# A change to a kernel

A Trainium2 kernel in Tile for eight cores. Each change is traced through the code before it is run; then its result is given, and at the end why.

## The inputs

From the reference program:

~~~python
kernel_name = 'mk_adaln_d1_jaxref_r8_68f77c'
~~~

The reference program's inputs, by name, type and shape, before any split over the cores:

~~~text
L0_attn_x: bfloat16 [16, 512, 128]
L0_attn_W_r: bfloat16 [128, 128]
L0_attn_b_r: bfloat16 [128]
L0_attn_W_k: bfloat16 [128, 128]
L0_attn_b_k: bfloat16 [128]
L0_attn_W_v: bfloat16 [128, 128]
L0_attn_b_v: bfloat16 [128]
L0_attn_W_td: bfloat16 [128, 128]
L0_attn_b_td: bfloat16 [128]
L0_attn_global_decay: bfloat16 [128]
L0_ffn_ln1_w: bfloat16 [128]
L0_ffn_c_attn_w: bfloat16 [128, 384]
L0_ffn_c_proj_w: bfloat16 [128, 128]
L0_ffn_ln2_w: bfloat16 [128]
L0_ffn_router_w: bfloat16 [128, 8]
L0_ffn_w1: bfloat16 [128, 2048]
L0_ffn_w2: bfloat16 [2048, 128]
L0_c: bfloat16 [16, 128]
L0_wmod: bfloat16 [128, 768]
~~~

## The kernel

This version passes the check below. Parts that the changes do not touch are left out, as marked.

~~~python
from contextlib import ExitStack, nullcontext
import concourse.bass as bass
from concourse import mybir
from concourse.masks import make_identity
F32 = mybir.dt.float32
F32R = mybir.dt.float32r
BF = mybir.dt.bfloat16
I32 = mybir.dt.int32
OP = mybir.AluOpType
AF = mybir.ActivationFunctionType
AX = mybir.AxisListType
ET = mybir.EngineType
NB = 2
T = 512
D = 128
L = 16
C = T // L
W = 64
SHIFT = 20.0
LN2C = 0.6931471805599453
LN20 = 2.995732273553991
SC = 24
SCL = 1.0 / (8.0 ** 0.5)
LIF_TOL2 = 1e-10
Z_LO, Z_HI = 1e-30, 1e30
def input_shard_spec():
    ax = ("core_a", "core_b", "hbm")
    return {"L0_attn_x": (ax, None, None), "L0_c": (ax, None)}
def kernel(tc, ins, outs):
    with ExitStack() as st:
        cp = st.enter_context(tc.sbuf_pool(name="const", bufs=1))
        wp = st.enter_context(tc.sbuf_pool(name="work", bufs=1))
        pp = st.enter_context(tc.psum_pool(name="ps", bufs=1))
        Kernel(tc, {k[3:]: v for k, v in ins.items()}, outs[0], cp, wp, pp).run()
def token_cols(i):
    t0 = 256 * (i // 2) + i % 2
    return slice(t0, t0 + 255, 2)
class Kernel:
    def __init__(self, tc, I, out, cp, wp, pp):
        self.tc, self.nc, self.I, self.out = tc, tc.nc, I, out
        self.cp, self.wp, self.pp = cp, wp, pp
        self.keep = {}
        self.u3e = {}
        self.phase, self.turn = 0, {}
        self.fill = lambda n=1: None
    def K(self, name, shape, dt=F32):
        if name not in self.keep:
            self.keep[name] = self.cp.tile(list(shape), dt, name=name)
        return self.keep[name]
    BANKS = ({"S": (0, 2), "Y": (4, 5), "A": (7,), "B": (6,)}, {"S": (0, 2, 4), "Y": (6,), "A": (7,), "B": (7,)})
    def psum(self, tag, name, shape, dt, n):
        banks = self.BANKS[self.phase][tag]
        k = self.turn.get((self.phase, tag), 0)
        self.turn[self.phase, tag] = k + 1
        bank = banks[k % len(banks)]
        return self.pp.tile(list(shape), dt, tag=f"{n}bank{bank}", bufs=1, offset=2048 * bank, name=name)
    def S(self, name):
        return self.psum("S", name, (128, 2, 512), F32, 2)
    def P(self, tag, name, shape=(128, 512), dt=F32):
        return self.psum(tag, name, shape, dt, 1)
    def loads(self):
        nc, K, I = self.nc, self.K, self.I
        V, A, G, SP, PE = nc.vector, nc.scalar, nc.gpsimd, nc.sync, nc.tensor
        x = [K(f"x{b}", [128, 4, 128], BF) for b in range(NB)]
        rows = K("rows", [7, 128], BF)
        crow = K("crow", [2, 128], BF)
        wnat = K("wnat", [128, 3, 128], BF)
        wmod = K("wmod", [128, 768], BF)
        bias = ["attn_b_k", "attn_b_td", "attn_global_decay", "attn_b_v", "attn_b_r", "ffn_ln1_w", "ffn_ln2_w"]
        def row(q, r):
            q.dma_start(out=rows[r:r + 1, :], in_=I[bias[r]][:].unsqueeze(0))
        SP.dma_start(out=x[0][:].rearrange("p (h i) d -> p h (i d)", i=2), in_=I["attn_x"][0].rearrange("(h p i) d -> p h (i d)", h=2, i=2))
        A.dma_start(out=crow[:], in_=I["c"][:, :])
        SP.dma_start(out=wnat[:, 0, :], in_=I["attn_W_k"][:, :])
        A.dma_start(out=wmod[:], in_=I["wmod"][:, :])
        SP.dma_start(out=x[1][:].rearrange("p (h i) d -> p h (i d)", i=2), in_=I["attn_x"][1].rearrange("(h p i) d -> p h (i d)", h=2, i=2))
        SP.dma_start(out=wnat[:, 1, :], in_=I["attn_W_v"][:, :])
        SP.dma_start(out=wnat[:, 2, :], in_=I["attn_W_r"][:, :])
        A.preload_act_table_set("natural_log_exp_and_others")
        row(SP, 0)
        row(SP, 1)
        cattn = K("cattn", [128, 384], BF)
        SP.dma_start(out=cattn[:], in_=I["ffn_c_attn_w"][:, :])
        cproj = K("cproj", [128, 128], BF)
        SP.dma_start(out=cproj[:], in_=I["ffn_c_proj_w"][:, :])
        rout = K("rout", [128, 8], BF)
# ... lines 87 to 96 left out
        G.tensor_copy(out=K("idb", [128, 128], BF)[:], in_=K("idf", 0)[:])
# ... lines 98 to 101 left out
    def warm_pe(self, rhs, n, tag="Y"):
        pw = self.P(tag, "pwarm")
        cols = rhs.free_size()
        for _ in range(n):
            self.nc.tensor.matmul(pw[:, 0:cols], lhsT=self.K("warm", 0)[:, 0:128], rhs=rhs, start=True, stop=True)
    def warm_after(self, src):
        pw = self.P("Y", "pwarm")
        self.nc.tensor.matmul(pw[:, 0:C], lhsT=self.K("idf", 0)[:], rhs=src, start=True, stop=True)
        self.warm_pe(self.K("warm", 0)[:], 22)
    def start(self):
        nc, K = self.nc, self.K
        V, A, PE = nc.vector, nc.scalar, nc.tensor
# ... lines 114 to 121 left out
        V.tensor_copy(out=cv[:], in_=pv[:])
        sle, slr, sil = K("sle", [128, 2]), K("slr", [128, 2]), K("sil", [128, 2])
        A.activation(out=sle[:], in_=cv[:], func=AF.Exp, scale=-1.0)
        silp = K("silp", [128, 2, 2], BF)
        side = [
# ... lines 127 to 131 left out
        xn = self.wp.tile([128, 4, 128], F32, name="xn0")
        pt = self.P("A", "pt")
        self.vectors_w()
        self.warm_pe(warm[:], 2)
        for i in range(4):
            V.tensor_scalar(out=xn[:, i, :], in0=x0[:, i, :], scalar1=mv0[:, i, 0:1], scalar2=rs0[:, i:i + 1], op0=OP.subtract, op1=OP.mult)
            PE.transpose(pt[:, i * 128:(i + 1) * 128], xn[:, i, :], K("idf", 0)[:])
            if i < 3:
                self.warm_pe(warm[:], 1)
            side[i]()
        V.tensor_sub(out=silp[:, 1, :], in0=sil[:], in1=silp[:, 0, :])
# ... lines 143 to 149 left out
        V.tensor_copy(out=mcol[:, 0, :], in_=pm[:, 0, :])
        V.tensor_scalar(out=mcol[:, 1, :], in0=pm[:, 1, :], scalar1=1.0, scalar2=None, op0=OP.add)
        return pt, mv1
    def vectors_w(self):
        nc, K = self.nc, self.K
        pw = self.P("Y", "pw", (128, 3, 128), BF)
        wT = K("wT", [128, 3, 128])
        for j in range(3):
            nc.tensor.transpose(pw[:, j, :], K("wnat", 0)[:, j, :], K("idb", 0)[:])
        nc.scalar.copy(out=wT[:], in_=pw[:])
    def vectors_b(self):
        nc, K = self.nc, self.K
        V, A, PE = nc.vector, nc.scalar, nc.tensor
        pv = self.P("B", "pvb", (128, 8), BF)
        PE.transpose(pv[:, 0:7], K("rows", 0)[:], K("idb", 0)[:7, :7])
        vec = K("vec", [128, 7])
        V.tensor_copy(out=vec[:], in_=pv[:, 0:7])
        nbr = K("nbr", [128, 1])
        V.tensor_scalar(out=nbr[:], in0=vec[:, 4:5], scalar1=-1.0, scalar2=None, op0=OP.mult)
        A.activation(out=K("tdg", [128, 2])[:], in_=vec[:, 1:3], func=AF.Exp)
    def moments(self, src, nm):
        V, wp = self.nc.vector, self.wp
        n = len(src)
        s6 = wp.tile([128, n, 6], F32, name=f"s6{nm}")
        mv = wp.tile([128, n, 2], F32, name=f"mv{nm}")
        for i in range(n):
            V.bn_stats(out=s6[:, i, :], in_=src[i])
        for i in range(n):
            V.bn_aggr(out=mv[:, i, :], in_=s6[:, i, :])
        return mv
    def rstd(self, mv, nm, on_act):
        nc, wp = self.nc, self.wp
        n = mv.shape[1]
        rs = wp.tile([128, n], F32, name=f"rs{nm}")
        ve = wp.tile([128, n], F32, name=f"ve{nm}")
        if on_act:
            nc.scalar.activation(out=ve[:], in_=mv[:, :, 1], func=AF.Ln, bias=1e-5)
            nc.scalar.activation(out=rs[:], in_=ve[:], func=AF.Exp, scale=-0.5)
        else:
            nc.vector.tensor_scalar(out=ve[:], in0=mv[:, :, 1], scalar1=1e-5, scalar2=None, op0=OP.add)
            nc.gpsimd.tensor_tensor(out=rs[:], in0=ve[:], in1=self.K("nhalf", 0)[:, 0:n], op=OP.pow)
        return rs
    def norm(self, dst, src, mv, rs, eng=None):
        for i in range(len(src)):
            (eng or self.nc.vector).tensor_scalar(out=dst[i], in0=src[i], scalar1=mv[:, i, 0:1], scalar2=rs[:, i:i + 1], op0=OP.subtract, op1=OP.mult)
    def pre_norm(self, b, mv):
        nc, K, wp = self.nc, self.K, self.wp
        rs = self.rstd(mv, f"a{b}", True)
        xn = wp.tile([128, 4, 128], F32, name=f"xn{b}")
        self.norm([xn[:, i, :] for i in range(4)], [K(f"x{b}", 0)[:, i, :] for i in range(4)], mv, rs)
        pt = self.P("A" if b == 0 else "B", "pt")
        for i in range(4):
            nc.tensor.transpose(pt[:, i * 128:(i + 1) * 128], xn[:, i, :], K("idf", 0)[:])
        return pt
    def pre_mm(self, b, pt):
        nc, K, wp = self.nc, self.K, self.wp
        V, A, G, PE = nc.vector, nc.scalar, nc.gpsimd, nc.tensor
        wT, mcol = K("wT", 0), K("mcol", 0)
        h1 = wp.tile([128, 512], F32, name=f"h1{b}")
        A.activation(out=h1[:].rearrange("d (h p i) -> d h i p", h=2, i=2), in_=pt[:].rearrange("d (h i p) -> d h i p", h=2, i=2), func=AF.Identity, scale=mcol[:, 1, b:b + 1], bias=mcol[:, 0, b:b + 1])
        if b == 0:
            self.vectors_b()
# ... lines 212 to 215 left out
        PE.matmul(zr, lhsT=wT[:, 2, :], rhs=h1[:], start=True, stop=True)
        return zk[:], zv, zr
    def pre_steps(self, b, zk, zv, zr):
        nc, K, wp = self.nc, self.K, self.wp
        V, A, G = nc.vector, nc.scalar, nc.gpsimd
        vec, tdg = K("vec", 0), K("tdg", 0)
        td, gd = tdg[:, 0:1].to_broadcast([128, 512]), tdg[:, 1:2]
        tile = lambda nm: wp.tile([128, 512], F32, name=f"{nm}{b}")[:]
        E = {}
        def ek():
            E["ek"] = tile("ek")
            A.activation(out=E["ek"], in_=zk, func=AF.Exp, bias=vec[:, 0:1])
        def en():
            E["en"] = tile("en")
            A.activation(out=E["en"], in_=zr, func=AF.Exp, scale=-1.0, bias=K("nbr", 0)[:])
        def en1():
            G.tensor_scalar(out=E["en"], in0=E["en"], scalar1=1.0, scalar2=1.0, op0=OP.mult, op1=OP.add)
        def sb():
            E["sb"] = tile("sb")
            V.tensor_tensor_scan(out=E["sb"], data0=td, data1=E["ek"], initial=0.0, op0=OP.mult, op1=OP.add)
        def kv():
            E["kv"] = tile("kv")
            V.scalar_tensor_tensor(out=E["kv"], in0=zv, scalar=vec[:, 3:4], in1=E["ek"], op0=OP.add, op1=OP.mult)
        def gkv():
            E["gkv"] = tile("h1")
            A.activation(out=E["gkv"], in_=E["kv"], func=AF.Copy, scale=gd)
        def sa():
            E["sa"] = tile("sa")
            V.tensor_tensor_scan(out=E["sa"], data0=td, data1=E["kv"], initial=0.0, op0=OP.mult, op1=OP.add)
        def num():
            G.tensor_add(out=E["sa"], in0=E["sa"], in1=E["gkv"])
        def den_v():
            E["gek"] = tile("gek")
            V.scalar_tensor_tensor(out=E["gek"], in0=E["ek"], scalar=gd, in1=E["sb"], op0=OP.mult, op1=OP.add)
        def den_v2():
            V.scalar_tensor_tensor(out=E["en"], in0=E["gek"], scalar=1e-6, in1=E["en"], op0=OP.add, op1=OP.mult)
        def gek():
            E["gek"] = tile("gek")
            A.activation(out=E["gek"], in_=E["ek"], func=AF.Identity, scale=gd, bias=1e-6)
        def den_g():
            G.tensor_add(out=E["gek"], in0=E["gek"], in1=E["sb"])
            G.tensor_mul(out=E["en"], in0=E["gek"], in1=E["en"])
        def lg():
            A.activation(out=E["sb"], in_=E["en"], func=AF.Ln, scale=2.0 ** -SC)
            A.activation(out=E["sb"], in_=E["sb"], func=AF.Exp, scale=-1.0, bias=LN20 - SC * LN2C)
        def div():
            V.tensor_mul(out=K(f"Pb{b}", 0)[:, W:], in0=E["sa"], in1=E["sb"])
        return locals()
    def lif_ops(self, b):
        K, wp, V = self.K, self.wp, self.nc.vector
        cur = None
        for j in range(W + L):
# ... lines 268 to 270 left out
            elif j < W:
                dst = wp.tile([128, C], F32, name=f"n{b}", bufs=3, tag=f"n{b}")[:]
            else:
                dst = K(f"No{b}", [128, C, L])[:, :, j - W]
            if j == 0:
                yield V.tensor_scalar(out=dst, in0=Pj, scalar1=-1.0, scalar2=None, op0=OP.mult)
            else:
                if j == W - 1 and b == 0:
                    self.warm_after(cur)
                qt = wp.tile([128, C], F32, name=f"q{b}", bufs=2, tag=f"q{b}")
                yield V.scalar_tensor_tensor(out=qt[:], in0=cur, scalar=0.3, in1=Pj, op0=OP.mult, op1=OP.subtract)
                yield V.scalar_tensor_tensor(out=dst, in0=cur, scalar=-1.0, in1=qt[:], op0=OP.is_lt, op1=OP.add)
            cur = dst
# ... lines 284 to 292 left out
        def fill(n=1):
            for _ in range(n):
                next(l1, None)
        self.fill = fill
    def lif_exact(self):
        K, V, tc = self.K, self.nc.vector, self.tc
        for b in range(NB):
            V.memset(K(f"Nw{b}", 0)[:], 0.0)
        with tc.For_i(0, C, 1):
            for b in range(NB):
                V.tensor_copy(out=K(f"Nw{b}", 0)[:, 1:C], in_=K(f"No{b}", 0)[:, 0:C - 1, L - 1])
            for j in range(L):
                for b in range(NB):
                    No, Nw = K(f"No{b}", 0), K(f"Nw{b}", 0)
                    cur = Nw[:] if j == 0 else No[:, :, j - 1]
                    Pj = K(f"Pb{b}", 0)[:].rearrange("p (c l) -> p c l", l=L)[:, W // L:W // L + C, j]
                    qt = self.wp.tile([128, C], F32, name=f"q{b}", bufs=2, tag=f"q{b}")
                    V.scalar_tensor_tensor(out=qt[:], in0=cur, scalar=0.3, in1=Pj, op0=OP.mult, op1=OP.subtract)
                    V.scalar_tensor_tensor(out=No[:, :, j], in0=cur, scalar=-1.0, in1=qt[:], op0=OP.is_lt, op1=OP.add)
    def prep_hm(self):
        hm = self.K("hm", [128, 4])
        self.nc.vector.tensor_reduce(out=hm[:], in_=self.K("idf", 0)[:].rearrange("p (g i d) -> p i g d", g=4, i=4), axis=AX.XY, op=OP.add)
    def prep(self):
        nc, K, wp = self.nc, self.K, self.wp
        V, A, G, PE = nc.vector, nc.scalar, nc.gpsimd, nc.tensor
        idf, wmod, vec = K("idf", 0), K("wmod", 0), K("vec", 0)
        silb = K("silb", [128, 2, 2, 128], BF)
        A.copy(out=silb[:], in_=K("silp", 0)[:].unsqueeze(3).to_broadcast([128, 2, 2, 128]))
        G.tensor_scalar(out=K("wq", [128, 384], F32R)[:], in0=K("cattn", 0)[:], scalar1=vec[:, 5:6], scalar2=1.0, op0=OP.mult, op1=OP.mult)
# ... lines 322 to 330 left out
        t1 = wp.tile([128, 2, 2, 128], F32, name="sf1")
        t2 = wp.tile([128, 2, 2, 128], F32, name="sf2")
        m = wp.tile([128, 2, 2, 128], F32, name="sfm")
        G.tensor_scalar(out=t1[:], in0=g, scalar1=0.25, scalar2=None, op0=OP.max)
        G.tensor_scalar(out=t2[:], in0=g, scalar1=-0.25, scalar2=None, op0=OP.min)
        G.tensor_scalar(out=m[:], in0=g, scalar1=0.0, scalar2=None, op0=OP.is_ge)
        G.tensor_sub(out=t1[:], in0=t1[:], in1=t2[:])
        G.tensor_mul(out=t1[:], in0=t1[:], in1=m[:])
        G.tensor_add(out=g, in0=t1[:], in1=t2[:])
        for b in range(NB):
            gad = wp.tile([128, 128], F32, name="gad")
# ... lines 342 to 347 left out
        G.tensor_copy(out=K("wpj", [128, 128], F32R)[:], in_=K("cproj", 0)[:])
        G.tensor_copy(out=K("wrt", [128, 8], F32R)[:], in_=K("rout", 0)[:])
        for b in range(NB):
            G.tensor_tensor(out=K(f"w2g{b}", [128, 16, 128], BF)[:], in0=K("w2", 0)[:], in1=mr[:, b, 3:4, :].to_broadcast([128, 16, 128]), op=OP.mult)
    def x2_mm(self, pss, b, halves=(0, 1)):
        PE, K = self.nc.tensor, self.K
        spk, dga = K(f"spk{b}", 0), K(f"dga{b}", 0)
        for i in [2 * h + i for h in halves for i in range(2)]:
            o = pss[i // 2][:, (i % 2) * 128:(i % 2 + 1) * 128]
            sl = spk[:, token_cols(i)]
            PE.matmul(o, lhsT=K("idb", 0)[:], rhs=K(f"x{b}", 0)[:, i, :], start=True, stop=False)
            PE.matmul(o, lhsT=sl, rhs=dga[:, 0, :], start=False, stop=False)
            PE.matmul(o, lhsT=sl, rhs=dga[:, 1, :], start=False, stop=True)
    def spikes(self, b, eng=None):
        (eng or self.nc.vector).tensor_scalar(out=self.K(f"spk{b}", [128, 512], BF)[:], in0=self.K(f"No{b}", 0)[:].rearrange("p c l -> p (c l)"), scalar1=-1.0, scalar2=None, op0=OP.is_lt)
    def x2_keep(self, b, src, eng=None):
        for h in range(2):
            dst = self.K(f"x2s{b}{h}", [128, 2, 128])[:].rearrange("p i d -> p (i d)")
            (eng.tensor_copy if eng else self.nc.scalar.copy)(out=dst, in_=src[h])
    def mod(self, b, dst, src, mv, rs, tiles):
        V, mr = self.nc.vector, self.K("mr", 0)
        def V1():
            for i in tiles:
                V.scalar_tensor_tensor(out=dst[i], in0=src[i], scalar=mv[:, i, 0:1], in1=mr[:, b, 2, :], op0=OP.subtract, op1=OP.mult)
        def V2():
            for i in tiles:
                V.scalar_tensor_tensor(out=dst[i], in0=dst[i], scalar=rs[:, i:i + 1], in1=mr[:, b, 1, :], op0=OP.mult, op1=OP.add)
        return V1, V2
    def mid_first(self):
        nc, K, wp, b = self.nc, self.K, self.wp, 0
        V, A, G, PE = nc.vector, nc.scalar, nc.gpsimd, nc.tensor
# ... lines 379 to 384 left out
        hn = [wp.tile([128, 2, 128], F32, name=f"hn{b}{h}") for h in range(2)]
# ... lines 386 to 398 left out
        hT = [wp.tile([128, 256], F32R, name=f"hT{b}{h}") for h in range(2)]
# ... lines 400 to 413 left out
        for h in range(2):
            sl = slice(256 * h, 256 * h + 256)
            V.tensor_scalar(out=K(f"qm{b}0", [128, 512], F32R)[:, sl], in0=pq[h][:], scalar1=hm[:, 0:1], scalar2=None, op0=OP.mult)
            A.copy(out=K(f"kT{b}{h}", [128, 256], F32R)[:], in_=pk[h][:, 0, 0:256])
        def rest():
# ... lines 419 to 431 left out
        for h in range(2):
            V.tensor_copy(out=qf[:, 256 * h:256 * h + 256], in_=pq[h][:])
            self.fill(2)
        return rest
    def q_mask(self, b, i, eng=None):
        (eng or self.nc.vector).tensor_scalar(out=self.K(f"qm{b}{i}", [128, 512], F32R)[:], in0=self.K(f"qf{b}", 0)[:], scalar1=self.K("hm", 0)[:, i:i + 1], scalar2=1.0, op0=OP.mult, op1=OP.mult)
    def v_hi(self, b, pv):
        self.nc.vector.tensor_copy(out=self.K(f"vaug{b}", 0)[:, :, :, 0:8], in_=pv[:].rearrange("p i (h d) -> p i h d", d=8))
    def v_lo(self, b, pv):
        va = self.K(f"vaug{b}", 0)
        self.nc.vector.tensor_sub(out=va[:, :, :, 8:16], in0=pv[:].rearrange("p i (h d) -> p i h d", d=8), in1=va[:, :, :, 0:8])
    def mid_steps(self, b):
        nc, K, wp = self.nc, self.K, self.wp
        V, A, G, PE = nc.vector, nc.scalar, nc.gpsimd, nc.tensor
# ... lines 446 to 448 left out
        E = {}
        E["pxi"] = [K(f"x2s{b}{i // 2}", [128, 2, 128])[:, i % 2, :] for i in range(4)]
        def x2(h):
            if h == 0:
                E["px"] = self.P("A", "px")
            self.x2_mm([E["px"][:, 0:256], E["px"][:, 256:512]], b, (h,))
        def keep():
            self.x2_keep(b, [E["px"][:, 0:256], E["px"][:, 256:512]], V)
        def m1():
            E["mv"] = self.moments(E["pxi"], f"b{b}x")
            E["rs"] = self.rstd(E["mv"], f"b{b}x", False)
            E["v"] = self.mod(b, hhi, E["pxi"], E["mv"], E["rs"], range(4))
        def m2():
            E["mv"] = self.moments(hhi, f"c{b}x")
            E["rs"] = self.rstd(E["mv"], f"c{b}x", False)
        def ap():
            E["hn"] = wp.tile([128, 4, 128], F32, name=f"xn{b}")
            self.norm([E["hn"][:, i, :] for i in range(4)], hhi, E["mv"], E["rs"])
        def tr(h):
            if h == 0:
                E["pt"] = self.P("A", "pt2")
            for i in range(2 * h, 2 * h + 2):
                PE.transpose(E["pt"][:, i * 128:(i + 1) * 128], E["hn"][:, i, :], idf[:])
        def ht():
            E["hT"] = wp.tile([128, 512], F32R, name=f"hT{b}")
            V.tensor_copy(out=E["hT"][:].rearrange("d (h p i) -> d h i p", h=2, i=2), in_=E["pt"][:].rearrange("d (h i p) -> d h i p", h=2, i=2))
        def q():
            E["pq"] = self.P("B", "pq")
            PE.matmul(E["pq"][:], lhsT=wq[:, 0:128], rhs=E["hT"][:], start=True, stop=True)
        def k():
            E["pk"] = self.P("A", "pk")
            PE.matmul(E["pk"][:], lhsT=wq[:, 128:256], rhs=E["hT"][:], start=True, stop=True)
        def evq():
            V.tensor_scalar(out=K(f"qm{b}0", [128, 512], F32R)[:], in0=E["pq"][:], scalar1=K("hm", 0)[:, 0:1], scalar2=None, op0=OP.mult)
            V.tensor_copy(out=K(f"qf{b}", [128, 512])[:], in_=E["pq"][:])
        def evk():
            for h in range(2):
                V.tensor_copy(out=K(f"kT{b}{h}", [128, 256], F32R)[:], in_=E["pk"][:, 256 * h:256 * h + 256])
        def vv():
            E["pv"] = self.P("B", "pvv", (128, 4, 128))
            for i in range(4):
                PE.matmul(E["pv"][:, i, :], lhsT=E["hT"][:, i * 128:(i + 1) * 128], rhs=wq[:, 256:384], start=True, stop=True)
        return dict(x20=lambda: x2(0), x21=lambda: x2(1), keep=keep, m1=m1, v1=lambda: E["v"][0](), v2=lambda: E["v"][1](), m2=m2, ap=ap, tr0=lambda: tr(0), tr1=lambda: tr(1), ht=ht, q=q, k=k, evq=evq, evk=evk, vv=vv,
                    vhi=lambda: self.v_hi(b, E["pv"]), vlo=lambda: self.v_lo(b, E["pv"]),
                    qm1=lambda: self.q_mask(b, 1, G), qm2=lambda: self.q_mask(b, 2, G), qm3=lambda: self.q_mask(b, 3, G))
    def attn_units(self, b):
        us = []
        for ip in range(2):
            us += [(b, k, i, gp) for k, i in (("u1", 2 * ip), ("u2", 2 * ip), ("u3", ip), ("u2", 2 * ip + 1), ("u1", 2 * ip + 1)) for gp in range(2)]
        return us
    def parts(self, u):
        _, k, i, gp = u
        if k == "u1":
            return [(gl, 2 * gp + gl, i, 0, 0) for gl in range(2)]
        if k == "u2":
            return [(gl, 2 * gp + gl, i, j, 0 if j == 1 else 384) for j in (1, 3) for gl in range(2)]
        return [(gl, 2 * gp + gl, 2 * i + il, 2, 256 * il) for il in range(2) for gl in range(2)]
    def scores_pair(self, u, w, pu, pw, warm=2):
        for _ in range(warm):
            self.nc.tensor.matmul(pu[:, 0, :], lhsT=self.K("warm", 0)[:, 0:128], rhs=self.K("warm", 0)[:], start=True, stop=True, skip_group_check=True)
        for x, y in zip(self.parts(u), self.parts(w)):
            for b, (bank, g, i, j, col), ps in ((u[0], x, pu), (w[0], y, pw)):
                n = 512 - 128 * j
                kt = self.K(f"kT{b}{j // 2}", 0)
                self.nc.tensor.matmul(ps[:, bank, col:col + n], lhsT=kt[32 * g:32 * g + 32, 128 * (j % 2):128 * (j % 2) + 128],
                                      rhs=self.K(f"qm{b}{i}", 0)[32 * g:32 * g + 32, 128 * j:512], start=True, stop=True, skip_group_check=True)
    def expo(self, u, ps):
        nc, nm = self.nc, u[1]
        e = self.wp.tile([128, 2, 512], BF, name=nm, tag=nm, bufs=4)
        nc.scalar.activation(out=e[:], in_=ps[:], func=AF.Exp, scale=SCL, bias=-SHIFT)
        ev = e[:].rearrange("p g (k c) -> p g k c", c=128)
        if nm == "u1":
            nc.gpsimd.affine_select(out=e[:, :, 0:128], in_=e[:, :, 0:128], pattern=[[0, 2], [1, 128]], compare_op=OP.is_ge, fill=0.0, base=0, channel_multiplier=-1)
        else:
            step = dict(u2=3, u3=2)[nm]
            nc.gpsimd.affine_select(out=ev[:, :, 0::step, :], in_=ev[:, :, 0::step, :], pattern=[[0, 2], [0, 2], [1, 128]], compare_op=OP.is_ge, fill=0.0, base=0, channel_multiplier=-1)
        return e
    def av_pv(self, u, e, only=None):
        b = u[0]
# ... lines 528 to 538 left out
    def normalise(self, b, i, yp):
        V, K, wp = self.nc.vector, self.K, self.wp
        ys, zall = K(f"ysb{b}", 0), K(f"zall{b}", 0)
        ypf = yp[:].rearrange("p a g s -> p (a g) s")
        y2 = wp.tile([128, 16, 8], F32, name="y2", bufs=2)
        V.tensor_reduce(out=y2[:], in_=ypf[:, :, 0:16].rearrange("p a (t d) -> p a d t", t=2), axis=AX.X, op=OP.add)
        rz = wp.tile([128, 16], F32, name="rz", bufs=2)
        V.reciprocal(out=rz[:], in_=ypf[:, :, 16])
        V.tensor_copy(out=zall[:, i, :], in_=ypf[:, :, 16])
        V.tensor_mul(out=ys[:].rearrange("p a (g i d) -> p (a g) i d", g=4, i=4)[:, :, i, :], in0=y2[:], in1=rz[:].unsqueeze(2).to_broadcast([128, 16, 8]))
    def attn_exact(self, b):
        nc, K, wp = self.nc, self.K, self.wp
        V, A, G, PE = nc.vector, nc.scalar, nc.gpsimd, nc.tensor
        qm, vaug = [K(f"qm{b}{i}", 0) for i in range(4)], K(f"vaug{b}", 0)
        kT = wp.tile([128, 512], F32R, name="hT1")
        for h in range(2):
            V.tensor_copy(out=kT[:, 256 * h:256 * h + 256], in_=K(f"kT{b}{h}", 0)[:])
        for i in range(4):
            yp = self.P("Y", "yp", (128, 4, 4, 17))
            for g in range(4):
                for qt in range(4):
# ... lines 560 to 562 left out
                    s = wp.tile([128, 512], F32, name="h10")
                    A.activation(out=s[:, 0:n], in_=ps[:, 0, 0:n], func=AF.Copy, scale=SCL)
                    G.affine_select(out=s[:, n - 128:n], in_=s[:, n - 128:n], pattern=[[-1, 128]], compare_op=OP.is_ge, fill=-3e38, base=0, channel_multiplier=1)
                    nm = wp.tile([128, 1], F32, name="nmx")
                    V.tensor_reduce(out=nm[:], in_=s[:, 0:n], axis=AX.X, op=OP.max)
                    V.tensor_scalar(out=nm[:], in0=nm[:], scalar1=-1.0, scalar2=None, op0=OP.mult)
                    p = wp.tile([128, 512], BF, name="h11")
                    A.activation(out=p[:, 0:n], in_=s[:, 0:n], func=AF.Exp, bias=nm[:])
                    pt = self.P("B", "ptx", (128, 512), BF)
                    for j in range(qt + 1):
                        PE.transpose(pt[:, 128 * j:128 * j + 128], p[:, 128 * j:128 * j + 128], K("idb", 0)[:])
                    pT = wp.tile([128, 512], BF, name="ek0")
                    V.tensor_copy(out=pT[:, 0:n], in_=pt[:, 0:n])
                    for j in range(qt + 1):
                        PE.matmul(yp[:, qt, g, :], lhsT=pT[:, 128 * j:128 * j + 128], rhs=vaug[:, j, 4 * g + i, :], start=(j == 0), stop=(j == qt), skip_group_check=True)
            self.normalise(b, i, yp)
    def post_steps(self, b, late=False):
        nc, K, wp = self.nc, self.K, self.wp
        V, A, G, PE = nc.vector, nc.scalar, nc.gpsimd, nc.tensor
        idf, vec, mr = K("idf", 0), K("vec", 0), K("mr", 0)
        ys = K(f"ysb{b}", 0)
        x3 = [K(f"acc{b}{h}", [128, 2, 128]) for h in range(2)]
        T2 = lambda t: [t[:, i, :] for i in range(2)]
        E = {}
        def tr(h):
            if h == 0:
                E["pt"] = self.P("B", "pt3")
            for i in range(2 * h, 2 * h + 2):
                PE.transpose(E["pt"][:, i * 128:(i + 1) * 128], ys[:, i, :], idf[:])
        def yt():
            E["yT"] = wp.tile([128, 512], F32R, name=f"hT{b}")
            V.tensor_copy(out=E["yT"][:], in_=E["pt"][:])
        def cp(h):
            if late:
                E["po", h] = self.P("AB"[h], "po", (128, 2, 128))[:]
            else:
                E["pof"] = E["pof"] if h else self.P("A", "po", (128, 4, 128))
                E["po", h] = E["pof"][:, 2 * h:2 * h + 2, :]
            for i in range(2):
                t = 2 * h + i
                PE.matmul(E["po", h][:, i, :], lhsT=E["yT"][:, token_cols(t)], rhs=K("wpj", 0)[:], start=True, stop=True)
        def add(h):
            V.tensor_add(out=x3[h][:], in0=E["po", h], in1=K(f"h2{b}{h}", 0)[:])
        def mom(h):
            E["mv", h] = self.moments(T2(x3[h]), f"d{b}{h}")
            E["rs", h] = self.rstd(E["mv", h], f"d{b}{h}", False)
        def ap(h):
            E["hn", h] = wp.tile([128, 2, 128], F32, name=f"hn{b}{h}")
            self.norm(T2(E["hn", h]), T2(x3[h]), E["mv", h], E["rs", h])
        def tr2(h):
            if late:
                E["pt", h] = self.P("AB"[h], "pt4", (128, 256))[:]
            else:
                E["ptf"] = E["ptf"] if h else self.P("A", "pt4")
                E["pt", h] = E["ptf"][:, 256 * h:256 * h + 256]
            for i in range(2):
                PE.transpose(E["pt", h][:, i * 128:(i + 1) * 128], E["hn", h][:, i, :], idf[:])
        def hb(h):
            hTb = K(f"hTb{b}{h}", [128, 256], BF)
            if late:
                A.activation(out=hTb[:], in_=E["pt", h], func=AF.Copy, scale=vec[:, 6:7])
            else:
                V.tensor_scalar(out=hTb[:], in0=E["pt", h], scalar1=vec[:, 6:7], scalar2=None, op0=OP.mult)
        def hr(h):
            E["hr", h] = wp.tile([128, 256], F32R, name=f"hTr{b}{h}")
            V.tensor_scalar(out=E["hr", h][:], in0=E["pt", h], scalar1=vec[:, 6:7], scalar2=None, op0=OP.mult)
        def rt():
            E["pr"] = self.P("B", "prt", (128, 4, 8))
            for i in range(4):
                PE.matmul(E["pr"][:, i, :], lhsT=E["hr", i // 2][:, (i % 2) * 128:(i % 2 + 1) * 128], rhs=K("wrt", 0)[:], start=True, stop=True)
        def top():
            lgt, m8 = K(f"lgt{b}", [128, 4, 8]), K(f"m8{b}", [128, 4, 8])
            V.tensor_copy(out=lgt[:], in_=E["pr"][:])
            for i in range(4):
                V.max(out=m8[:, i, :], in_=lgt[:, i, :])
            V.tensor_sub(out=K(f"dm{b}", [128, 4])[:], in0=m8[:, :, 0], in1=m8[:, :, 1])
        def xg(h):
            G.tensor_tensor(out=x3[h][:], in0=x3[h][:], in1=mr[:, b, 3:4, :].to_broadcast([128, 2, 128]), op=OP.mult)
        def ac():
            for h in range(2):
                G.tensor_add(out=x3[h][:], in0=x3[h][:], in1=K(f"x2s{b}{h}", 0)[:])
        return dict(tr0=lambda: tr(0), tr1=lambda: tr(1), yt=yt, cp0=lambda: cp(0), cp1=lambda: cp(1), add0=lambda: add(0), add1=lambda: add(1),
                    mom0=lambda: mom(0), mom1=lambda: mom(1), ap0=lambda: ap(0), ap1=lambda: ap(1),
                    tr20=lambda: tr2(0), tr21=lambda: tr2(1), hb0=lambda: hb(0), hr0=lambda: hr(0), hb1=lambda: hb(1), hr1=lambda: hr(1),
                    rt=rt, top=top, xg0=lambda: xg(0), xg1=lambda: xg(1), ac=ac)
    def gate(self, b, tanh):
        K, wp, A = self.K, self.wp, self.nc.scalar
        dm = K(f"dm{b}", 0)
        th = wp.tile([128, 4], F32, name=f"th{b}")
        p2 = wp.tile([128, 4], F32, name=f"p2{b}")
        if tanh:
            ed = None
            A.activation(out=th[:], in_=dm[:], func=AF.Tanh, scale=0.5)
        else:
            ed = wp.tile([128, 4], F32, name=f"ed{b}")
            A.activation(out=ed[:], in_=dm[:], func=AF.Exp, scale=-1.0)
        def first():
            self.gate_p2(tanh, th, p2, ed)
            return lambda: self.gate_rest(b, th, p2)
        return first
    def gate_p2(self, tanh, th, p2, ed):
        V = self.nc.vector
        if tanh:
            V.tensor_scalar(out=p2[:], in0=th[:], scalar1=-0.5, scalar2=0.5, op0=OP.mult, op1=OP.add)
        else:
            V.tensor_scalar(out=th[:], in0=ed[:], scalar1=1.0, scalar2=None, op0=OP.add)
            V.reciprocal(out=th[:], in_=th[:])
            V.tensor_mul(out=p2[:], in0=ed[:], in1=th[:])
            V.tensor_scalar(out=th[:], in0=p2[:], scalar1=-2.0, scalar2=1.0, op0=OP.mult, op1=OP.add)
    def gate_rest(self, b, th, p2):
        K, wp, V = self.K, self.wp, self.nc.vector
        lgt, m8 = K(f"lgt{b}", 0), K(f"m8{b}", 0)
        k1 = wp.tile([128, 4, 8], F32, name=f"k1{b}")
        k2 = wp.tile([128, 4, 8], F32, name=f"k2{b}")
        s8 = [128, 4, 8]
        V.tensor_tensor(out=k2[:], in0=lgt[:], in1=m8[:, :, 1:2].to_broadcast(s8), op=OP.is_ge)
        V.tensor_tensor(out=k1[:], in0=lgt[:], in1=m8[:, :, 0:1].to_broadcast(s8), op=OP.is_ge)
        V.tensor_mul(out=k2[:], in0=k2[:], in1=p2[:].unsqueeze(2).to_broadcast(s8))
        V.tensor_mul(out=k1[:], in0=k1[:], in1=th[:].unsqueeze(2).to_broadcast(s8))
        V.tensor_add(out=K(f"gate{b}", [128, 4, 8])[:], in0=k1[:], in1=k2[:])
    def moe_units(self, b, halves):
        return [(b, halves, h, u) for h in range(halves) for u in range(8 // halves)]
    def up(self, m):
        b, ne, h, u = m
        ph = self.S("ph")
        phv = ph[:].rearrange("p a (f n) -> p (a f) n", n=512 // ne)
        for s in range(2 * ne):
            c0 = (u * 2 * ne + s) * 128
            for hh in ([0, 1] if ne == 1 else [h]):
                d0 = 256 * hh if ne == 1 else 0
                self.nc.tensor.matmul(phv[:, s, d0:d0 + 256], lhsT=self.K("w1", 0)[:, c0:c0 + 128], rhs=self.K(f"hTb{b}{hh}", 0)[:], start=True, stop=True, skip_group_check=True)
        return phv
    def gelu(self, m, phv):
        b, ne, h, u = m
        hg = self.wp.tile([128, 2 * ne, 512 // ne], BF, name="hg", tag="hg", bufs=5)
        self.nc.scalar.activation(out=hg[:], in_=phv[:], func=AF.Gelu)
        return hg
    def down(self, m, hg):
        b, ne, h, u = m
        K, PE, V = self.K, self.nc.tensor, self.nc.vector
        nt = 4 // ne
        w2g, gate = K(f"w2g{b}", 0), K(f"gate{b}", 0)
        py = self.P("Y", "py", (128, ne, nt, 128))
        for a in range(ne):
            e = u * ne + a
            for t in range(nt):
                for f in range(2):
                    PE.matmul(py[:, a, t, :], lhsT=hg[:, 2 * a + f, t * 128:(t + 1) * 128], rhs=w2g[:, 2 * e + f, :], start=(f == 0), stop=(f == 1), skip_group_check=True)
        return py
    def accum(self, m, py):
        b, ne, h, u = m
        K, V = self.K, self.nc.vector
        nt = 4 // ne
        gate = K(f"gate{b}", 0)
        for a in range(ne):
            e = u * ne + a
            for t in range(nt):
                tt = h * nt + t
                acc = K(f"acc{b}{tt // 2}", 0)[:, tt % 2, :]
                dst = K(f"ob{b}{tt // 2}", [128, 2, 128], BF)[:, tt % 2, :] if e == 7 else acc
                V.scalar_tensor_tensor(out=dst, in0=py[:, a, t, :], scalar=gate[:, tt, e:e + 1], in1=acc, op0=OP.mult, op1=OP.add)
    def accum_pool(self, m, py):
        b, ne, h, u = m
        K, V, G = self.K, self.nc.vector, self.nc.gpsimd
        nt = 4 // ne
        g = K(f"gate{b}", 0)[:, h * nt:(h + 1) * nt, u * ne:(u + 1) * ne].rearrange("p t a -> p a t").unsqueeze(3).to_broadcast([128, ne, nt, 128])
        pd = self.wp.tile([128, ne, nt, 128], BF, name="pd", tag="pd", bufs=4)
        V.tensor_tensor(out=pd[:], in0=py[:], in1=g, op=OP.mult)
        for s in range(2):
            acc = K(f"acc{b}{s if ne == 1 else h}", 0)
            src = pd[:, 0, 2 * s:2 * s + 2, :] if ne == 1 else pd[:, s, :, :]
            G.tensor_add(out=acc[:], in0=acc[:], in1=src)
    def check_lif(self):
        K, wp, V = self.K, self.wp, self.nc.vector
        ok = K("ok", [128, 4])
        for b in range(NB):
            d = wp.tile([128, C], F32, name="ckd")
            V.tensor_sub(out=d[:, 1:C], in0=K(f"Nw{b}", 0)[:, 1:C], in1=K(f"No{b}", 0)[:, 0:C - 1, L - 1])
            V.tensor_mul(out=d[:, 1:C], in0=d[:, 1:C], in1=d[:, 1:C])
            V.tensor_scalar(out=d[:, 1:C], in0=d[:, 1:C], scalar1=LIF_TOL2, scalar2=None, op0=OP.is_le)
            V.tensor_reduce(out=ok[:, b:b + 1], in_=d[:, 1:C], axis=AX.X, op=OP.min)
    def check_z(self, b):
        K, V = self.K, self.nc.vector
        z = K(f"zall{b}", 0)[:].rearrange("p i s -> p (i s)")
        f = self.wp.tile([128, 64], F32, name="ckz")
        V.tensor_scalar(out=f[:], in0=z, scalar1=Z_LO, scalar2=None, op0=OP.is_ge)
        V.scalar_tensor_tensor(out=f[:], in0=z, scalar=Z_HI, in1=f[:], op0=OP.is_le, op1=OP.mult)
        V.tensor_reduce(out=K("ok", 0)[:, 2 + b:3 + b], in_=f[:], axis=AX.X, op=OP.min)
    def check_core(self):
        K, V = self.K, self.nc.vector
        okm = K("okm", [128, 1])
        V.tensor_reduce(out=okm[:], in_=K("ok", 0)[:], axis=AX.X, op=OP.min)
        def total():
            pc = self.P("A", "pc", (1, 16))
            self.nc.tensor.matmul(pc[:], lhsT=okm[:], rhs=K("ones1", 0)[:], start=True, stop=True)
            return lambda: V.tensor_copy(out=K("okc", [1, 16])[:], in_=pc[:])
        return total
    def exchange(self, pieces, flag):
        K = self.K
        bufs = {p: K("every%d%d" % p, [128, 8, 256], BF) for p in pieces}
        if flag:
            bufs["flag"] = K("okall", [1, 8, 16])
        cc = self.cc_stack.enter_context(self.tc.collective(replica_groups=[list(range(8))], shared_outs=[t[:] for t in bufs.values()], sems=len(bufs)))
        self.cc, self.cc_bufs, self.cc_sems = cc, bufs, dict(zip(bufs, cc.sems))
    def bcast(self, p, src):
        cc, dst, sem = self.cc, self.cc_bufs[p], self.cc_sems[p]
        inc = cc.remote_dma_broadcast_einops(dst[:], src, remote_sem=sem, repeat="R p f -> S p R f")
        cc.wait_inc(sem, inc, acquire=[dst[:]])
    def check_all(self):
        K, V = self.K, self.nc.vector
        m = K("okmin", [1, 1])
        V.tensor_reduce(out=m[:], in_=K("okall", 0)[:], axis=AX.XY, op=OP.min)
        V.tensor_copy(out=K("flag", [1, 1], I32)[:], in_=m[:])
    def send(self, b, h):
        self.bcast((b, h), self.K(f"ob{b}{h}", 0)[:].rearrange("p i d -> p (i d)"))
    def store(self, b, h):
        dst = self.out.rearrange("(r b) (h p i) d -> b h p r (i d)", b=2, h=2, i=2)
        self.nc.sync.dma_start(out=dst[b, h], in_=self.K(f"every{b}{h}", 0)[:])
    FORCE = False
    def run(self):
        tc, nc, K = self.tc, self.nc, self.K
        for b in range(NB):
            K(f"ysb{b}", [128, 4, 128])
            K(f"zall{b}", [128, 4, 16])
            K(f"gate{b}", [128, 4, 8])
        self.yp = {}
        with tc.manual_schedule():
# ... lines 790 to 806 left out
            v = nc.values_load(K("flag", 0)[:], min_val=0, max_val=128)
        with tc.If(v < (1000 if self.FORCE else 128), preferred_fallthrough_block=False):
            self.lif_exact()
            self.yp = {}
            for b in range(NB):
# ... lines 812 to 815 left out
                for f in self.post_steps(b).values():
                    f()
                self.gate(b, True)()()
                for m in self.moe_units(b, 1):
                    self.accum(m, self.down(m, self.gelu(m, self.up(m))))
            with ExitStack() as self.cc_stack:
                ps = [(b, h) for b in range(NB) for h in range(2)]
                self.exchange(ps, False)
                for p in ps:
                    self.send(*p)
                for p in ps:
                    self.store(*p)
    def stream(self, rest):
        K = self.K
        U = self.attn_units(0) + self.attn_units(1)
        M = self.moe_units(0, 1) + self.moe_units(1, 2)
        bg = {}
        def at(slot, *fs):
            bg.setdefault(slot, []).extend(fs)
        ms = self.mid_steps(1)
        for slot, k in ((2, "x20"), (3, "x21"), (4, "keep"), (4, "m1"), (5, "v1"), (6, "v2"), (7, "m2"), (9, "ap"), (12, "tr0"), (12, "tr1"), (12, "ht"), (14, "q"), (14, "evq"), (16, "k"),
                        (16, "evk"), (18, "vv"), (18, "vhi"), (18, "vlo"), (20, "qm1"), (21, "qm2"), (22, "qm3")):
# ... lines 838 to 840 left out
        for slot, k in ((24, "tr0"), (25, "tr1"), (26, "yt"), (28, "cp0"), (28, "cp1"), (29, "add0"), (29, "mom0"), (29, "add1"), (29, "mom1"), (30, "ap0"), (31, "ap1"), (34, "tr20"), (34, "tr21"),
                        (35, "hb0"), (35, "hr0"), (35, "hb1"), (35, "hr1"), (37, "rt"), (38, "top")):
            at(slot, p0[k])
        at(24, lambda: self.check_z(0))
        p1 = self.post_steps(1, late=True)
        nU, nM = len(U), len(M)
        self.phase = 1
        ps, es = {t: self.S("sc") for t in range(2)}, {}
        self.scores_pair(U[0], U[1], ps[0], ps[1], 0)
        rest()
        for t in range(0, nU, 2):
            es[t] = self.expo(U[t], ps.pop(t))
            if t + 2 < nU:
                for w in (t + 2, t + 3):
                    ps[w] = self.S("sc")
                self.scores_pair(U[t + 2], U[t + 3], ps[t + 2], ps[t + 3])
            for f in bg.get(t, []):
                f()
            es[t + 1] = self.expo(U[t + 1], ps.pop(t + 1))
            if t == nU - 2:
                self.phase, self.turn[0, "S"] = 0, 1
                ps[nU] = self.up(M[0])
            if t >= 4:
                for w in (t - 4, t - 3):
                    self.attn_finish(U, es, w)
            for f in bg.get(t + 1, []):
                f()
        A = self.nc.scalar
        gate0 = self.gate(0, False)
        A.preload_act_table_set("gelu_and_others")
        self.exchange([(0, 0), (0, 1), (1, 0), (1, 1)], True)
        hg, py = {}, {}
        def G(*ts):
            for t in ts:
                hg[t] = self.gelu(M[t], ps.pop(nU + t))
        def U_(*ts):
            for t in ts:
                if nU + t not in ps:
                    ps[nU + t] = self.up(M[t])
        def D(*ts):
            for t in ts:
                py[t] = self.down(M[t], hg.pop(t))
        def MP(*ts):
            for t in ts:
                self.accum_pool(M[t], py.pop(t))
        def MV(*ts):
            for t in ts:
                self.accum(M[t], py.pop(t))
        def P(*ks):
            for k in ks:
                p1[k]()
        for t in (nU - 4, nU - 3):
            self.attn_finish(U, es, t)
        self.warm_pe(K("warm", 0)[:], 2)
        U_(1)
        for t in (nU - 2, nU - 1):
            self.attn_finish(U, es, t)
        self.warm_pe(K("warm", 0)[:], 2)
        for k in ("xg0", "xg1", "ac"):
            p0[k]()
        G(0)
        U_(2)
        G(1)
        P("tr0", "tr1")
        gate0 = gate0()
        P("yt")
        G(2)
        U_(3)
        P("cp0", "cp1")
        gate0()
        U_(4)
        G(3)
        D(0)
        P("add0", "mom0")
        MP(0)
        U_(5)
        G(4)
        D(1)
        P("ap0", "add1", "mom1")
        U_(6)
        G(5)
        D(2)
        P("tr20")
        MP(1)
        P("hb0", "hr0")
        G(6)
        U_(7)
        P("ap1", "xg0")
        D(3)
        MP(2)
        P("tr21")
        U_(8)
        G(7)
        P("hb1", "hr1")
        D(4)
        MP(3)
        P("rt", "top")
        G(8)
        gate1 = self.gate(1, True)
        P("xg1")
        D(5)
        MP(4)
        gate1()()
        U_(12)
        G(12)
        D(6)
        MP(5)
        U_(13)
        P("ac")
        MV(6)
        D(7)
        MV(7)
        self.send(0, 0)
        self.send(0, 1)
        self.store(0, 0)
        self.store(0, 1)
        D(8)
        G(13)
        U_(9)
        MP(8)
        D(12)
        G(9)
        U_(10)
        MP(12)
        D(13)
        G(10)
        U_(11)
        MP(13)
        D(9)
        G(11)
        U_(14)
        MV(9)
        D(10)
        G(14)
        U_(15)
        MV(10)
        D(11)
        G(15)
        self.check_z(1)
        core = self.check_core()
        MV(11)
        self.send(1, 0)
        self.store(1, 0)
        D(14)
        MV(14)
        core = core()
        core()
        self.bcast("flag", K("okc", 0)[:])
        D(15)
        MV(15)
        self.send(1, 1)
        self.store(1, 1)
        self.check_all()
    def attn_finish(self, U, es, t):
        b, k, i, gp = U[t]
        e = es[t]
        if k == "u3":
            self.av_pv(U[t], e, 2 * i)
            self.u3e[b, i, gp] = (U[t], e)
            if gp == 1:
                self.normalise(b, 2 * i, self.yp[b, 2 * i][0])
            return
        self.av_pv(U[t], e)
        if k == "u1" and i % 2 == 1:
            u3, e3 = self.u3e[b, i // 2, gp]
            self.av_pv(u3, e3, i)
            if gp == 1:
                self.normalise(b, i, self.yp[b, i][0])
~~~

## The check

Each version is built for the chip and then run in the instruction-level simulator with its race detector on. The run must end, and the outputs must be finite and agree with the reference within bounds. A version can fail by a data race, a semaphore race, a deadlock, NaN or inf, wrong values, a read of memory that it has not written, or a refusal by the build. The simulator fills memory that was never written with NaN and refuses most reads of bytes that still belong to an earlier tile. Tile gives a tile its slot at its first write; tiles of one tag take their slots in the order in which the code first writes them, while other ready work may be reordered; a deadlock over slots is found when the kernel is built.

## Change 1, to the kernel above

~~~diff
--- before.py
+++ after.py
@@ -47,7 +47,8 @@
         if name not in self.keep:
             self.keep[name] = self.cp.tile(list(shape), dt, name=name)
         return self.keep[name]
-    BANKS = ({"S": (0, 2), "Y": (4, 5), "A": (7,), "B": (6,)}, {"S": (0, 2, 4), "Y": (6,), "A": (7,), "B": (7,)})
+    BANKS = ({"S": (0, 2), "Y": (4, 5), "A": (7,), "B": (6,)}, {"S": (0, 2, 4), "Y": (6,), "A": (7,), "B": (7,)},
+             {"S": (0, 2), "Y": (4, 5, 6, 7), "A": (7,), "B": (6,)})
     def psum(self, tag, name, shape, dt, n):
         banks = self.BANKS[self.phase][tag]
         k = self.turn.get((self.phase, tag), 0)
@@ -625,6 +626,8 @@
                 V.tensor_scalar(out=hTb[:], in0=E["pt", h], scalar1=vec[:, 6:7], scalar2=None, op0=OP.mult)
         def hr(h):
             E["hr", h] = wp.tile([128, 256], F32R, name=f"hTr{b}{h}")
+            if late:
+                return A.activation(out=E["hr", h][:], in_=E["pt", h], func=AF.Copy, scale=vec[:, 6:7])
             V.tensor_scalar(out=E["hr", h][:], in0=E["pt", h], scalar1=vec[:, 6:7], scalar2=None, op0=OP.mult)
         def rt():
             E["pr"] = self.P("B", "prt", (128, 4, 8))
@@ -721,13 +724,18 @@
                 acc = K(f"acc{b}{tt // 2}", 0)[:, tt % 2, :]
                 dst = K(f"ob{b}{tt // 2}", [128, 2, 128], BF)[:, tt % 2, :] if e == 7 else acc
                 V.scalar_tensor_tensor(out=dst, in0=py[:, a, t, :], scalar=gate[:, tt, e:e + 1], in1=acc, op0=OP.mult, op1=OP.add)
-    def accum_pool(self, m, py):
+    def accum_pool(self, m, py, act=False):
         b, ne, h, u = m
         K, V, G = self.K, self.nc.vector, self.nc.gpsimd
         nt = 4 // ne
         g = K(f"gate{b}", 0)[:, h * nt:(h + 1) * nt, u * ne:(u + 1) * ne].rearrange("p t a -> p a t").unsqueeze(3).to_broadcast([128, ne, nt, 128])
         pd = self.wp.tile([128, ne, nt, 128], BF, name="pd", tag="pd", bufs=4)
-        V.tensor_tensor(out=pd[:], in0=py[:], in1=g, op=OP.mult)
+        if act:
+            for a in range(ne):
+                for t in range(nt):
+                    self.nc.scalar.activation(out=pd[:, a, t, :], in_=py[:, a, t, :], func=AF.Copy, scale=K(f"gate{b}", 0)[:, h * nt + t, u * ne + a:u * ne + a + 1])
+        else:
+            V.tensor_tensor(out=pd[:], in0=py[:], in1=g, op=OP.mult)
         for s in range(2):
             acc = K(f"acc{b}{s if ne == 1 else h}", 0)
             src = pd[:, 0, 2 * s:2 * s + 2, :] if ne == 1 else pd[:, s, :, :]
@@ -883,6 +891,9 @@
         def MP(*ts):
             for t in ts:
                 self.accum_pool(M[t], py.pop(t))
+        def MA(*ts):
+            for t in ts:
+                self.accum_pool(M[t], py.pop(t), True)
         def MV(*ts):
             for t in ts:
                 self.accum(M[t], py.pop(t))
@@ -903,6 +914,8 @@
         G(1)
         P("tr0", "tr1")
         gate0 = gate0()
+        self.check_z(1)
+        core = self.check_core()
         P("yt")
         G(2)
         U_(3)
@@ -921,8 +934,9 @@
         G(5)
         D(2)
         P("tr20")
-        MP(1)
-        P("hb0", "hr0")
+        P("hb0")
+        MA(1)
+        P("hr0")
         G(6)
         U_(7)
         P("ap1", "xg0")
@@ -933,7 +947,7 @@
         G(7)
         P("hb1", "hr1")
         D(4)
-        MP(3)
+        MA(3)
         P("rt", "top")
         G(8)
         gate1 = self.gate(1, True)
@@ -944,23 +958,24 @@
         U_(12)
         G(12)
         D(6)
-        MP(5)
+        MA(5)
         U_(13)
+        self.phase, self.turn[2, "Y"] = 2, 2
+        D(8)
+        G(13)
+        MP(8)
         P("ac")
+        D(7)
+        U_(9)
         MV(6)
-        D(7)
+        G(9)
+        D(12)
+        U_(10)
         MV(7)
         self.send(0, 0)
         self.send(0, 1)
         self.store(0, 0)
         self.store(0, 1)
-        D(8)
-        G(13)
-        U_(9)
-        MP(8)
-        D(12)
-        G(9)
-        U_(10)
         MP(12)
         D(13)
         G(10)
@@ -976,8 +991,6 @@
         MV(10)
         D(11)
         G(15)
-        self.check_z(1)
-        core = self.check_core()
         MV(11)
         self.send(1, 0)
         self.store(1, 0)
@@ -991,6 +1004,7 @@
         self.send(1, 1)
         self.store(1, 1)
         self.check_all()
+        self.phase = 0
     def attn_finish(self, U, es, t):
         b, k, i, gp = U[t]
         e = es[t]
~~~

### Trace

1. The diff, hunk by hunk.
- `BANKS` gains index 2: S (0, 2), Y (4, 5, 6, 7), A (7,), B (6,).
- `hr(h)`: when late, an ACT Copy from `pt` writes `hTr1{h}` (F32R).
- `accum_pool` gains `act`: ACT Copies from `py` into `pd` with a per-partition gate scale.
- `MA` helper added.
- `check_z(1)` and `check_core()` move up, between `gate0 = gate0()` and `P("yt")`.
- Units 1, 3, 5 switch from MP to MA; `hb0` is issued before MA(1), `hr0` after it.
- After `U_(13)`: phase 2 with `turn[2, "Y"] = 2`; D(8), G(13), MP(8) move before `ac`; U_(9), G(9), D(12), U_(10) interleave with MV(6) and MV(7).
- `self.phase = 0` at the end of `stream`.

2. Y banks, phase 0. The starting parity depends on left-out lines, so call the two banks p and q. D(0) takes p, D(1) q, D(2) p after MP(0). D(3) takes q; its predecessor is read by MA(1), already written in the code. D(4) takes p after MP(2), D(5) q after MA(3), D(6) p after MP(4). MA(5) then empties q. No tile is written before its predecessor's reader is issued.

3. Y banks, phase 2. Does any new D land on a bank whose old tile is read only later? Index 2 gives D(8) bank 6, index 3 gives D(7) bank 7, then D(12) 4, D(13) 5, D(9) 6, D(10) 7, D(11) 4, D(14) 5, D(15) 6.
- Bank 6 before D(8): late `tr21` put `pt4` there, read by `hb1` and `hr1`; then `prt`, read by `top`. `P("rt", "top")` precedes D(8).
- Bank 7 before D(7): `tr20`'s `pt4`, read by `hb0` and `hr0`, both earlier.
- Banks 4 and 5 before D(12) and D(13): py5 is read by MA(5) and py6 by MV(6). MV(6) stands before D(12), so either parity works.
- D(9) on 6: MP(8) is earlier. D(10) on 7: MV(7) is earlier. D(11) on 4: MP(12). D(14) on 5: MP(13). D(15) on 6: MV(9).
Each reuse follows the old reader in code.

4. `pc` in phase 2 is A, bank 7, tag `1bank7`, the same tag the Y tiles use there. Its predecessor is py10, read by `MV(10)`, well before `core = core()`. No later D takes bank 7. The tag string `f"{n}bank{bank}"` is shared by A, B and Y, so Tile sees one slot, not two aliases. A full `py` is 512 fp32 = 2048 bytes, exactly the bank.

5. Does the phase switch disturb the S alternation? In phase 0 the index was set to 1: U0 bank 2, U1 0, U2 2, U3 0, U4 2, U5 0, U6 2, U7 0, U8 2, U12 0, U13 2. Phase 2 has no S count yet, so U9 starts at index 0, bank 0. That is what index 12 would have given. U9's predecessor U12 is read by G(12), before. U10 takes bank 2, after G(13). U11 takes 0 after G(9), U14 takes 2 after G(10), U15 takes 0 after G(11). The alternation is preserved.

6. `hg`, five slots: allocations run 0, 1, 2, 3, 4, 5, 6, 7, 8, 12, 13, 9, 10, 11, 14, 15. In strict rotation, 12 needs D(4), 13 needs D(5), 9 needs D(6), 10 needs D(7), 11 needs D(8), 14 needs D(12), 15 needs D(13). All stand earlier. At most four are live after a G in the early part. No cycle over this tag.

7. `pd`, four slots: order 0, 1, 2, 3, 4, 5, 8, 12, 13. Each is read by two Pool adds issued in the same call, so a later writer, ACT or DVE, depends only on earlier Pool work. Tile orders ACT's write against Pool's read by its dependency tracking, as it did for DVE.

8. The MA operands. For M[1] = (0, 1, 0, 1): ne 1, nt 4, so four Copies, `pd[:, 0, t, :]` from `py[:, 0, t, :]`, scale `gate0[:, t, 1:2]`, shape [128, 1]. M[5] uses column 5. This equals the broadcast product. All 512 columns of `pd` are written before Pool reads them. `gate0` is filled by the `gate0()` call before D(0). The Trainium skill's ScalarE page lets an ACTIVATE take per-partition scale pointers, read PSUM, and lists copy as filler in every table set, so gelu's set need not switch. The bf16 output is in SBUF, so the narrow PSUM-write rule is not touched.

9. Late `hr` on ACT: PSUM fp32 source, SBUF F32R output, scale `vec[:, 6:7]`. `hb` late already has that form with BF, and `kT` in `mid_first` is an ACT copy into F32R. Copy with scale is one multiply, the same value as DVE's. `rt` reads `hr` for both halves after `hr1` is issued. `tr21` writes bank 6, not the bank 7 half being read, so no bank is shared there.

10. Can ACT stall for ever on MA? MA(1) waits for D(1), which precedes it; PE's later U_(6) needs G(4), D(2) needs G(2), both ahead of MA(1) on ACT. `hb0` waits for `tr20`, whose inputs come from `ap0`, earlier on DVE. MA(3) needs D(3), and MA(5) needs D(5), again earlier. Every wait points backwards in code, so per-engine order gives no cycle.

11. Moved checks. `check_z(1)` reads `zall1`, written by `normalise(1, i)`. The last, i = 3, comes from `attn_finish(U, es, nU - 1)`, before G(0). `okm` needs `ok` columns 0 to 3: column 2 from slot 24, column 3 from `check_z(1)`. The `check_lif` call is in left-out code, but `check_core` is followed in `stream` by printed lines with no such call, and hidden lines of the streamed loop run before it. The `total` closure still reads `okm` later.

12. MP(8) ahead of `ac`: does `acc10` lose a term? `xg0` multiplies it first and `xg1` handles `acc11`; both are issued before. MP(8) then adds into `acc10`, and `ac` adds `x2s10`. Both are additions on Pool into fp32, so only rounding order changes. gate1 is written by `gate1()()` after MP(4), before MP(8). `mom0` and `ap0` read the accumulator earlier.

13. The e == 7 writes: MV(7) writes `ob00` and `ob01` after units 0 to 6 for b = 0; the sends follow. MV(11) follows units 8, 9, 10; MV(15) follows 12, 13, 14. Every unit is consumed once; the removed copies of D(8), U_(9) and the others match their new places.

14. The fallback inside `tc.If` needs phase 0, and the last line of `stream` restores it. All phase-2 tiles have been read by then. The collective's buffers and increments are unchanged in number.

15. Weighing: nothing found breaks order, shape or bytes. The riskiest access is D(8) into bank 6 straight after the router tile; `P("rt", "top")` ahead of it closes it, and D(7) in bank 7 is closed by `hr0`. What remains is the left-out code. The forecast is a pass.

Verdict before the run: it passes the check (chance of passing: 90 in 100).

### Result

The version passed the check.

## Why change 1 passed

A near version deadlocked:

~~~text
concourse.bass_interp.DeadlockException: Deadlock detected!
Tile sc_3778 (needed by I-3779, InstMatmult from kernel.py::563) is waiting for a slot of tag '2bank0' of pool 'ps' (bufs=1); all of that tag's slots are held by sc_3738.
Tile ptx_3710 (needed by I-3711, InstMatmult from kernel.py::574) is waiting for a slot of tag '1bank6' of pool 'ps' (bufs=1); all of that tag's slots are held by yp_3680.
Tile h10_3740 (needed by I-3741, InstActivation from kernel.py::565) is waiting for a slot of tag 'h10' (without tag= or offset=, a tile's tag is its name) of pool 'work' (bufs=1); all of that tag's slots are held by h10_3719.
[cut]
~~~

From that version to this one (the hunks that bear on the fault; 9 others are left out):

~~~diff
--- before.py
+++ after.py
@@ -994,4 +1005,5 @@
         self.store(1, 1)
         self.check_all()
+        self.phase = 0
     def attn_finish(self, U, es, t):
         b, k, i, gp = U[t]
~~~

The change could most easily break in the fallback after `stream`. Phase 2 gives Y `(4, 5, 6, 7)` and B `(6,)`, and `psum` tags both `1bank6` with `bufs=1`. In `attn_exact`, `yp` (tag Y) stays live across every `g` and `qt`, while each inner trip draws `ptx` (tag B) and then feeds `yp` through `pT`. If `yp` sits in bank 6, it takes the slot at its first matmul, after the first trip's `ptx` has been read; the next trip's `ptx` then waits for a tile whose last writers, and its reader `normalise`, come after that `ptx` itself.

`self.phase = 0` at the end of `stream` prevents this: phase 0 gives Y `(4, 5)`, B `(6,)`, A `(7,)`, so `yp` and `ptx` never share a slot.

The near version lacks that line. Its message shows this pair: `ptx_3710` waits for `1bank6`, held by `yp_3680`. The waits of `h10_3740` and `sc_3778` are likely knock-on, since the score pipeline behind `ptx` stalls. The four-bank rotation reaches bank 6 once in four draws; which `yp` that was depends on left-out lines. The rule, one slot per bank tag, comes from the code and the message. The build found the cycle although the branch is conditional.

Inside `stream` the same sharing is safe because each earlier tile's reader precedes the reuse: `P("rt", "top")` before `D(8)`, `MP(8)` before `D(9)`.

The trace in hindsight. The forecast was right. Step 14 named the deciding line, "The fallback inside `tc.If` needs phase 0", but did not say why: phase-2 Y includes B's bank 6, and `yp` outlives `ptx`. Step 15 ranked `D(8)` as riskiest instead, a place that step 3 had closed.

The recounts hold: nine phase-2 Y draws from index 2 on banks 6, 7, 4, 5, 6, 7, 4, 5, 6; five `hg` slots; the S alternation.

Step 11's `ok` columns 0 and 1 rested on left-out lines; the pass shows, for this version in the simulator, that they were written before `check_core` read them. Step 2's parity is not settled by the pass and need not be, since its argument holds for either bank. The version was not run on a chip.

To carry over. When a change adds a bank map that lets one PSUM tag rotate into another tag's bank, check every later user of the map, a conditional fallback included, for a long-lived tile that must be fed by a tile of the other tag; check where the mode is set back.
